# Splitting the Pool engine's row gathers of the GRU and GCN sum phases into an index copy one group ahead and two gather parts

A Trainium2 kernel in raw Bass, reviewed for correctness before it was run.

## The reference

~~~python
import numpy as np
import jax
import jax.numpy as jnp
def _softmax(x, axis=-1):
    return jax.nn.softmax(x, axis=axis)
def _gelu(x):
    return jax.nn.gelu(x, approximate=True)
def _silu(x):
    return jax.nn.silu(x)
def _sigmoid(x):
    return jax.nn.sigmoid(x)
def _layernorm(x, axis=-1, eps=1e-05):
    m = jnp.mean(x, axis=axis, keepdims=True)
    v = jnp.var(x, axis=axis, keepdims=True)
    return (x - m) / jnp.sqrt(v + eps)
def _scatter_add(tgt, idx, src, axis=0):
    return tgt.at[idx].add(src)
def _segment_sum(src, seg, n):
    return jax.ops.segment_sum(src, seg, n)
kernel_name = 'mk_gnn_preln_d4_gnn_r8_dc490e'
def setup_inputs(seed: int=0):
    np.random.seed(seed)
    _w = jnp.asarray
    def _rec_inputs():
        import jax
        import jax.numpy as jnp
        _gk = jax.random.key(seed)
        x = -0.000202 + 1 * jax.random.normal(jax.random.fold_in(_gk, 1), (12500, 128), jnp.float32)
        src = jax.random.randint(jax.random.fold_in(_gk, 2), (200000,), 0, 12500, jnp.int32)
        dst = jax.random.randint(jax.random.fold_in(_gk, 3), (200000,), 0, 12500, jnp.int32)
        _o = jnp.argsort(dst, stable=True)
        src = src[_o]
        dst = dst[_o]
        edge_attr_64 = -8.16379e-05 + 0.999858 * jax.random.normal(jax.random.fold_in(_gk, 12), (200000, 64), jnp.float32)
        edge_type_50 = jax.random.randint(jax.random.fold_in(_gk, 14), (200000,), 0, 50, jnp.int32)
        edge_type_9 = jax.random.randint(jax.random.fold_in(_gk, 15), (200000,), 0, 9, jnp.int32)
        return (x, src, dst, edge_attr_64, edge_type_50, edge_type_9)
    x, src, dst, edge_attr_64, edge_type_50, edge_type_9 = _rec_inputs()
    def _L0_gnn_setup():
        import jax, jax.numpy as jnp
        import numpy as np
        NUM_EDGE_TYPES = 8
        HIDDEN = 128
        N_NODES = 6250
        N_EDGES = 75000
        def _gru_cell(x, h, W_ih, W_hh, b_ih, b_hh):
            H = h.shape[-1]
            gi = x @ W_ih.T + b_ih
            gh = h @ W_hh.T + b_hh
            i_r, i_z, i_n = (gi[:, :H], gi[:, H:2 * H], gi[:, 2 * H:])
            h_r, h_z, h_n = (gh[:, :H], gh[:, H:2 * H], gh[:, 2 * H:])
            r = jax.nn.sigmoid(i_r + h_r)
            z = jax.nn.sigmoid(i_z + h_z)
            n = jnp.tanh(i_n + r * h_n)
            return (1.0 - z) * n + z * h
        key = jax.random.key(seed)
        ks = jax.random.split(key, 10)
        H = HIDDEN
        h = jax.random.normal(ks[0], (N_NODES, H), dtype=jnp.float32)
        edge_index = jax.random.randint(ks[1], (2, N_EDGES), 0, N_NODES, dtype=jnp.int32)
        edge_type = jax.random.randint(ks[2], (N_EDGES,), 0, NUM_EDGE_TYPES + 1, dtype=jnp.int32)
        s = 1.0 / np.sqrt(H)
        W_msg = jax.random.uniform(ks[3], (H, H), jnp.float32, -s, s)
        b_msg = jax.random.uniform(ks[4], (H,), jnp.float32, -s, s)
        edge_embed = jax.random.normal(ks[5], (NUM_EDGE_TYPES + 1, H), dtype=jnp.float32)
        W_ih = jax.random.uniform(ks[6], (3 * H, H), jnp.float32, -s, s)
        W_hh = jax.random.uniform(ks[7], (3 * H, H), jnp.float32, -s, s)
        b_ih = jax.random.uniform(ks[8], (3 * H,), jnp.float32, -s, s)
        b_hh = jax.random.uniform(ks[9], (3 * H,), jnp.float32, -s, s)
        return {'h': h, 'edge_index': edge_index, 'edge_type': edge_type, 'num_nodes': N_NODES, 'W_msg': W_msg, 'b_msg': b_msg, 'edge_embed': edge_embed, 'W_ih': W_ih, 'W_hh': W_hh, 'b_ih': b_ih, 'b_hh': b_hh}
    _L0_gnn_all = _L0_gnn_setup()
    _L0_gnn_in = {k: v for k, v in _L0_gnn_all.items() if k in ('W_msg', 'b_msg', 'edge_embed', 'W_ih', 'W_hh', 'b_ih', 'b_hh')}
    del _L0_gnn_all
    def _L1_gnn_setup():
        import jax, jax.numpy as jnp
        import numpy as np
        N_NODES = 12500
        N_EDGES = 400000
        DIM = 128
        LN_EPS = 1e-05
        key = jax.random.key(seed)
        k1, k2, k3, k4 = jax.random.split(key, 4)
        x = jax.random.normal(k1, (N_NODES, DIM), dtype=jnp.float32)
        edge_index = jax.random.randint(k2, (2, N_EDGES), 0, N_NODES, dtype=jnp.int64)
        scale = 1.0 / np.sqrt(DIM)
        W = jax.random.uniform(k3, (DIM, DIM), minval=-scale, maxval=scale, dtype=jnp.float32)
        b = jax.random.uniform(k4, (DIM,), minval=-scale, maxval=scale, dtype=jnp.float32)
        gamma = jnp.ones((DIM,), dtype=jnp.float32)
        beta = jnp.zeros((DIM,), dtype=jnp.float32)
        return {'x': x, 'edge_index': edge_index, 'W': W, 'b': b, 'gamma': gamma, 'beta': beta}
    _L1_gnn_all = _L1_gnn_setup()
    _L1_gnn_in = {k: v for k, v in _L1_gnn_all.items() if k in ('W', 'b', 'gamma', 'beta')}
    del _L1_gnn_all
    def _L2_gnn_setup():
        import jax, jax.numpy as jnp
        import numpy as np
        N_ENT = 2048
        N_REL = 50
        D = 128
        B = 4
        E = 32768
        key = jax.random.key(seed)
        k1, k2, k3, k4, k5, k6 = jax.random.split(key, 6)
        x = jax.random.normal(k1, (N_ENT, D), dtype=jnp.float32)
        bases = jax.random.normal(k2, (B, D, D), dtype=jnp.float32) * 0.05
        comps = jax.random.normal(k3, (N_REL, B), dtype=jnp.float32)
        alpha = jax.random.normal(k4, (N_REL, 1), dtype=jnp.float32)
        edge_index = jax.random.randint(k5, (2, E), 0, N_ENT, dtype=jnp.int64)
        edge_type = jax.random.randint(k6, (E,), 0, N_REL, dtype=jnp.int64)
        return {'x': x, 'bases': bases, 'comps': comps, 'alpha': alpha, 'edge_index': edge_index, 'edge_type': edge_type}
    _L2_gnn_all = _L2_gnn_setup()
    _L2_gnn_in = {k: v for k, v in _L2_gnn_all.items() if k in ('bases', 'comps', 'alpha')}
    del _L2_gnn_all
    def _L3_gnn_setup():
        import jax, jax.numpy as jnp
        import numpy as np
        N_NODES = 12500
        N_EDGES = 200000
        NDIM_IN = 128
        EDIMS = 64
        NDIM_OUT = 128
        NUM_HEADS = 4
        HEAD_DIM = NDIM_OUT // NUM_HEADS
        key = jax.random.key(seed)
        ks = jax.random.split(key, 10)
        in_dim = NDIM_IN + EDIMS
        b1 = float(np.sqrt(6.0 / (in_dim + NDIM_OUT)))
        b2 = float(np.sqrt(6.0 / (NDIM_OUT + NDIM_OUT)))
        bav = float(np.sqrt(6.0 / (NUM_HEADS + HEAD_DIM)))
        return {'nfeats': jax.random.normal(ks[0], (N_NODES, NDIM_IN), dtype=jnp.float32), 'efeats': jax.random.normal(ks[1], (N_EDGES, EDIMS), dtype=jnp.float32), 'src': jax.random.randint(ks[2], (N_EDGES,), 0, N_NODES, dtype=jnp.int32), 'dst': jax.random.randint(ks[3], (N_EDGES,), 0, N_NODES, dtype=jnp.int32), 'W_proj_w': jax.random.uniform(ks[4], (NDIM_OUT, in_dim), jnp.float32, -b1, b1), 'W_proj_b': jnp.zeros((NDIM_OUT,), jnp.float32), 'attn_vec': jax.random.uniform(ks[5], (NUM_HEADS, HEAD_DIM), jnp.float32, -bav, bav), 'W_out_w': jax.random.uniform(ks[6], (NDIM_OUT, NDIM_OUT), jnp.float32, -b2, b2), 'W_out_b': jnp.zeros((NDIM_OUT,), jnp.float32), 'ln_gamma': jnp.ones((NDIM_OUT,), jnp.float32), 'ln_beta': jnp.zeros((NDIM_OUT,), jnp.float32)}
    _L3_gnn_all = _L3_gnn_setup()
    _L3_gnn_in = {k: v for k, v in _L3_gnn_all.items() if k in ('W_proj_w', 'W_proj_b', 'attn_vec', 'W_out_w', 'W_out_b', 'ln_gamma', 'ln_beta')}
    del _L3_gnn_all
    return {'x': x, 'src': src, 'dst': dst, 'edge_attr_64': edge_attr_64, 'edge_type_50': edge_type_50, 'edge_type_9': edge_type_9, 'L0_gnn_W_msg': _L0_gnn_in['W_msg'], 'L0_gnn_b_msg': _L0_gnn_in['b_msg'], 'L0_gnn_edge_embed': _L0_gnn_in['edge_embed'], 'L0_gnn_W_ih': _L0_gnn_in['W_ih'], 'L0_gnn_W_hh': _L0_gnn_in['W_hh'], 'L0_gnn_b_ih': _L0_gnn_in['b_ih'], 'L0_gnn_b_hh': _L0_gnn_in['b_hh'], 'L1_gnn_W': _L1_gnn_in['W'], 'L1_gnn_b': _L1_gnn_in['b'], 'L1_gnn_gamma': _L1_gnn_in['gamma'], 'L1_gnn_beta': _L1_gnn_in['beta'], 'L2_gnn_bases': _L2_gnn_in['bases'], 'L2_gnn_comps': _L2_gnn_in['comps'], 'L2_gnn_alpha': _L2_gnn_in['alpha'], 'L3_gnn_W_proj_w': _L3_gnn_in['W_proj_w'], 'L3_gnn_W_proj_b': _L3_gnn_in['W_proj_b'], 'L3_gnn_attn_vec': _L3_gnn_in['attn_vec'], 'L3_gnn_W_out_w': _L3_gnn_in['W_out_w'], 'L3_gnn_W_out_b': _L3_gnn_in['W_out_b'], 'L3_gnn_ln_gamma': _L3_gnn_in['ln_gamma'], 'L3_gnn_ln_beta': _L3_gnn_in['ln_beta']}
def reference(x, src, dst, edge_attr_64, edge_type_50, edge_type_9, L0_gnn_W_msg, L0_gnn_b_msg, L0_gnn_edge_embed, L0_gnn_W_ih, L0_gnn_W_hh, L0_gnn_b_ih, L0_gnn_b_hh, L1_gnn_W, L1_gnn_b, L1_gnn_gamma, L1_gnn_beta, L2_gnn_bases, L2_gnn_comps, L2_gnn_alpha, L3_gnn_W_proj_w, L3_gnn_W_proj_b, L3_gnn_attn_vec, L3_gnn_W_out_w, L3_gnn_W_out_b, L3_gnn_ln_gamma, L3_gnn_ln_beta):
    import jax
    import jax.numpy as jnp
    def _L0_gnn_ref(h, edge_index, edge_type, num_nodes, W_msg, b_msg, edge_embed, W_ih, W_hh, b_ih, b_hh):
        import jax, jax.numpy as jnp
        import numpy as np
        NUM_EDGE_TYPES = 8
        HIDDEN = 128
        N_NODES = 6250
        N_EDGES = 75000
        def _gru_cell(x, h, W_ih, W_hh, b_ih, b_hh):
            H = h.shape[-1]
            gi = x @ W_ih.T + b_ih
            gh = h @ W_hh.T + b_hh
            i_r, i_z, i_n = (gi[:, :H], gi[:, H:2 * H], gi[:, 2 * H:])
            h_r, h_z, h_n = (gh[:, :H], gh[:, H:2 * H], gh[:, 2 * H:])
            r = jax.nn.sigmoid(i_r + h_r)
            z = jax.nn.sigmoid(i_z + h_z)
            n = jnp.tanh(i_n + r * h_n)
            return (1.0 - z) * n + z * h
        src = edge_index[0]
        dst = edge_index[1]
        src_h = h[src] @ W_msg.T + b_msg
        emb = edge_embed[jnp.clip(edge_type, 0, NUM_EDGE_TYPES)]
        msg = src_h + emb
        messages = jax.ops.segment_sum(msg, dst, num_segments=num_nodes)
        h_new = _gru_cell(messages, h[:num_nodes], W_ih, W_hh, b_ih, b_hh)
        result = jnp.zeros_like(h).at[:num_nodes].set(h_new)
        return result
    def _L1_gnn_ref(x, edge_index, W, b, gamma, beta):
        import jax, jax.numpy as jnp
        import numpy as np
        N_NODES = 12500
        N_EDGES = 400000
        DIM = 128
        LN_EPS = 1e-05
        N = x.shape[0]
        loops = jnp.arange(N, dtype=edge_index.dtype)
        row = jnp.concatenate([edge_index[0], loops])
        col = jnp.concatenate([edge_index[1], loops])
        deg = jax.ops.segment_sum(jnp.ones_like(col, dtype=x.dtype), col, num_segments=N)
        deg_inv_sqrt = jnp.where(deg > 0, jax.lax.rsqrt(jnp.maximum(deg, 1.0)), 0.0)
        norm = deg_inv_sqrt[row] * deg_inv_sqrt[col]
        msg = norm[:, None] * x[row]
        agg = jax.ops.segment_sum(msg, col, num_segments=N)
        out = agg @ W.T + b
        mean = jnp.mean(out, axis=-1, keepdims=True)
        var = jnp.mean(jnp.square(out - mean), axis=-1, keepdims=True)
        out = (out - mean) * jax.lax.rsqrt(var + LN_EPS) * gamma + beta
        return out
    def _L2_gnn_ref(x, bases, comps, alpha, edge_index, edge_type):
        import jax, jax.numpy as jnp
        import numpy as np
        N_ENT = 2048
        N_REL = 50
        D = 128
        B = 4
        E = 32768
        n = x.shape[0]
        row, col = (edge_index[0], edge_index[1])
        ones = jnp.ones(row.shape, x.dtype)
        deg = jax.ops.segment_sum(ones, row, num_segments=n)
        deg_inv = jnp.where(deg > 0, jax.lax.rsqrt(jnp.maximum(deg, 1.0)), 0.0)
        norm = deg_inv[row] * deg_inv[col]
        h_j = x[col]
        c_e = comps[edge_type]
        hj_b = c_e[:, :, None] * h_j[:, None, :]
        msg = jnp.einsum('ebd,bdf->ef', hj_b, bases)
        msg = msg * alpha[edge_type] * norm[:, None]
        out = jax.ops.segment_sum(msg, row, num_segments=n)
        return out
    def _L3_gnn_ref(nfeats, efeats, src, dst, W_proj_w, W_proj_b, attn_vec, W_out_w, W_out_b, ln_gamma, ln_beta):
        import jax, jax.numpy as jnp
        import numpy as np
        N_NODES = 12500
        N_EDGES = 200000
        NDIM_IN = 128
        EDIMS = 64
        NDIM_OUT = 128
        NUM_HEADS = 4
        HEAD_DIM = NDIM_OUT // NUM_HEADS
        N = nfeats.shape[0]
        H, D = attn_vec.shape
        x = jnp.concatenate([nfeats[src], efeats], axis=1)
        x_proj = (x @ W_proj_w.T + W_proj_b).reshape(-1, H, D)
        e = jnp.sum(x_proj * attn_vec, axis=-1)
        emax = jax.ops.segment_max(e, dst, num_segments=N)
        ex = jnp.exp(e - emax[dst])
        denom = jax.ops.segment_sum(ex, dst, num_segments=N)
        alpha = ex / denom[dst]
        m = (x_proj * alpha[:, :, None]).reshape(-1, H * D)
        h_neigh = jax.ops.segment_sum(m, dst, num_segments=N)
        h = jax.nn.relu((h_neigh + nfeats) @ W_out_w.T + W_out_b)
        mu = jnp.mean(h, axis=-1, keepdims=True)
        var = jnp.mean((h - mu) ** 2, axis=-1, keepdims=True)
        return (h - mu) * jax.lax.rsqrt(var + 1e-05) * ln_gamma + ln_beta
    edge_index = jnp.stack([src, dst])
    h = jnp.maximum(_layernorm(x, axis=-1), 0.0)
    x = x + _L0_gnn_ref(h, edge_index, edge_type_9, 12500, L0_gnn_W_msg, L0_gnn_b_msg, L0_gnn_edge_embed, L0_gnn_W_ih, L0_gnn_W_hh, L0_gnn_b_ih, L0_gnn_b_hh)
    h = jnp.maximum(_layernorm(x, axis=-1), 0.0)
    x = x + _L1_gnn_ref(h, edge_index, L1_gnn_W, L1_gnn_b, L1_gnn_gamma, L1_gnn_beta)
    h = jnp.maximum(_layernorm(x, axis=-1), 0.0)
    x = x + _L2_gnn_ref(h, L2_gnn_bases, L2_gnn_comps, L2_gnn_alpha, edge_index, edge_type_50)
    h = jnp.maximum(_layernorm(x, axis=-1), 0.0)
    x = x + _L3_gnn_ref(h, edge_attr_64, src, dst, L3_gnn_W_proj_w, L3_gnn_W_proj_b, L3_gnn_attn_vec, L3_gnn_W_out_w, L3_gnn_W_out_b, L3_gnn_ln_gamma, L3_gnn_ln_beta)
    return x
_drawn_inputs = setup_inputs
def setup_inputs(seed=0):
    import zlib
    import numpy as np
    out = dict(_drawn_inputs(seed))
    spreads = {'L1_gnn_gamma': (1.0, 0.2),
     'L1_gnn_beta': (0.0, 0.1),
     'L3_gnn_W_proj_b': (0.0, 0.1),
     'L3_gnn_W_out_b': (0.0, 0.1),
     'L3_gnn_ln_gamma': (1.0, 0.2),
     'L3_gnn_ln_beta': (0.0, 0.1)}
    factors = {'L0_gnn_b_ih': 6.321, 'L0_gnn_b_hh': 7.879}
    for name, (base, spread) in spreads.items():
        noise = np.random.default_rng([zlib.crc32(name.encode()), seed]).standard_normal(out[name].shape)
        drawn = base * np.exp(spread * noise) if base else spread * noise
        out[name] = jnp.asarray(drawn.astype(out[name].dtype))
    for name, factor in factors.items():
        out[name] = (out[name] * factor).astype(out[name].dtype)
    return out
~~~

## The kernel before

This version passed the check below.

Parts that the change does not touch are left out, as marked.

~~~python
from contextlib import ExitStack
import concourse.bass as bass
from concourse import mybir
P = 128
F = 128
J = 4
GE = P * J
W = 64
U = 4
GB = 8
R = 8
LAG = 2
DEN = 32
IB = 4
SC = 8
AB = 2
B = 2 * SC
Q = 4
COPIES = 4
T9 = 9
T50 = 50
HEADS = 4
HD = F // HEADS
ED = 64
BASES = 4
IDS = 5
EPS = 1e-5
FAR = -1.0e6
BIG = 1.0e30
ALU = mybir.AluOpType
ACT = mybir.ActivationFunctionType
AX_X = mybir.AxisListType.X
# ... lines 33 to 56 left out
WEIGHTS = {
# ... lines 58 to 61 left out
EARLY = ("msg_wT", "ih_wT", "hh_wT", "gcn_wT", "bases", "gate_b", "gcn_b", "gcn_gamma", "gcn_beta", "embed_b", "ones", "node_wT", "proj_b")
# ... lines 63 to 75 left out
def setup_phase(nc, S, a, t):
    NB, NGP, NT, N, TR = S.NB, S.NGP, S.NT, S.N, S.NR // P
# ... lines 78 to 80 left out
    CHUNKS = 4
    cuts = [full_n * q // CHUNKS for q in range(CHUNKS + 1)]
    ends = cuts[:CHUNKS] + [TR]
    with ExitStack() as c:
        sb = lambda n, s, d=F32: c.enter_context(nc.sbuf_tensor(f"setup_{n}", s, d))
        sem = lambda n: c.enter_context(nc.semaphore(n))
# ... lines 87 to 106 left out
        ps_small = c.enter_context(nc.psum_tensor("ps_small", [P, 512], F32))
        ps_base = c.enter_context(nc.psum_tensor("ps_base", [P, 512], F32))
        ps_ones = c.enter_context(nc.psum_tensor("ps_ones", [P, 512], F32))
        ps_t = [c.enter_context(nc.psum_tensor(f"ps_t{k}", [P, J, P], F32)) for k in range(2)]
# ... lines 111 to 124 left out
        ps_w = [c.enter_context(nc.psum_tensor(f"w_ps{k}", [P, 512], F32)) for k in range(2)]
        ps_head = c.enter_context(nc.psum_tensor("w_ps_head", [P, 512], F32))
# ... lines 127 to 221 left out
        def _(v):
# ... lines 223 to 304 left out
            link(v.tensor_scalar(below[:, :], cols[:, :], 0.0, unique[:, 0:1], ALU.is_lt, ALU.mult))
            link(v.tensor_tensor(t["src_i"][:, :], cols[:, :], below[:, :], ALU.add))
            link(v.tensor_scalar(part_i[:, :], t["src_i"][:, :], 7, None, ALU.arith_shift_right))
            link(v.tensor_copy(t["hi"][:, :], part_i[:, :]))
            link(v.tensor_scalar(part_i[:, :], t["src_i"][:, :], P - 1, None, ALU.bitwise_and))
            link(v.tensor_copy(t["lo"][:, :], part_i[:, :]))
            v.wait_ge(w_loaded, 16 * len(loads))
# ... lines 312 to 377 left out
def wide_turns(eng, S, t, turn, after):
# ... lines 379 to 387 left out
    with eng.Else():
        eng.nop()
def pipelined(eng, S, t, stages, in_order=None, after=None):
    turns = S.NGP // U
    wide = eng.value_load(t["wide"][0:1, 0:1], min_val=0, max_val=1)
    last = max(1, -(-max(ahead for ahead, _ in stages) // U))
    last = min(last, turns)
    def step(i, s):
        for ahead, stage in stages:
# ... lines 397 to 399 left out
    with eng.If(wide > 0):
        with eng.Fori(0, turns) as i:
            with eng.Fori(0, S.NWIN) as w:
                for s in range(U):
                    for stage in in_order or [stage for _, stage in stages]:
                        stage(i, w + i * S.NWIN, w, s)
        if after is not None:
            after(turns * S.NWIN)
    with eng.Else():
        for s in range(-max(ahead for ahead, _ in stages), 0):
            step(0, s)
        if turns > last:
            with eng.Fori(0, turns - last) as i:
                for s in range(U):
                    step(i, s)
        for i in range(turns - last, turns):
            for s in range(U):
                step(i, s)
        if after is not None:
            after(turns)
def with_nodes(eng, S, t, stages, nodes, in_order=None, after=None):
    bodies = S.NGP // GB
    ahead_most = max([ahead for ahead, _ in stages], default=0)
    at_most = max([at for at, _ in nodes], default=0)
    last = -(-ahead_most // GB)
    wide = eng.value_load(t["wide"][0:1, 0:1], min_val=0, max_val=1)
    def step(i, s):
# ... lines 427 to 437 left out
    with eng.If(wide > 0):
        with eng.Fori(0, bodies) as i:
            with eng.Fori(0, S.NWIN) as w:
                for s in range(GB):
                    for stage in in_order or [stage for _, stage in stages]:
                        stage(i, w + i * S.NWIN, w, s)
        if nodes:
# ... lines 445 to 449 left out
    with eng.Else():
# ... lines 451 to 453 left out
        for i in range(min(lead, bodies)):
            for s in range(GB):
                step(i, s)
        end = min(bodies - last, S.PAIRS + LAG + min(0, min(at for at, _ in nodes) // GB)) if nodes else bodies - last
        if end > lead:
            with eng.Fori(lead, end) as i:
# ... lines 460 to 465 left out
        if after is not None:
            after(bodies)
def wide_only(eng, S, t, before, in_order, after=None):
    turns = S.NGP // U
    wide = eng.value_load(t["wide"][0:1, 0:1], min_val=0, max_val=1)
    with eng.If(wide > 0):
        before()
        with eng.Fori(0, turns) as i:
            with eng.Fori(0, S.NWIN) as w:
                for s in range(U):
                    for stage in in_order:
                        stage(i, w + i * S.NWIN, w, s)
        if after is not None:
            after(turns * S.NWIN)
    with eng.Else():
        eng.nop()
def narrow_only(eng, S, t, before, stages, nodes=(), after=None):
    turns, per_body = -(-S.NGP // B), B // GB
    ahead_most = max(ahead for ahead, _ in stages)
    at_most = max([at for at, _ in nodes], default=0)
    last = min(turns, -(-ahead_most // B) + 1)
    lead = -(-(LAG + at_most // GB + 1) // per_body) if nodes else 0
    ends = max(turns, -(-(S.PAIRS + LAG + at_most // GB) // per_body)) if nodes else turns
# ... lines 489 to 499 left out
    with eng.If(wide > 0):
        eng.nop()
    with eng.Else():
        before()
        for s in range(-ahead_most, 0):
            step(0, s)
        for i in range(min(lead, turns - last)):
            for s in range(B):
                step(i, s)
        if turns - last > lead:
            with eng.Fori(lead, turns - last) as i:
                for s in range(B):
                    step(i, s)
        for i in range(turns - last, ends):
            for s in range(B):
                step(i, s)
        if after is not None:
            after()
def window_start(eng, S, t, g, w):
    if w is None:
        return eng.value_load(t["base"][0:1, ds(g, 1)], min_val=0, max_val=S.N - 1)
    return w * W
def one_hot(v, t, out, g, w, op=ALU.is_equal, columns=None):
    rel = bcast(t["dst_rel"][:, ds(g * J, J)], 2, W)
    window = bcast(t["iota"][:, 0:W] if columns is None else columns[:, 0:W], 1, J)
    if w is None:
        return v.tensor_tensor(out, rel, window, op)
    return v.scalar_tensor_tensor(out, rel, t["win0"][:, ds(w, 1)], window, ALU.subtract, op)
def tiles_of(table, at, n):
    return table.rearrange("(n p) f -> p n f", p=P)[:, ds(at, n), :]
def sum_gru_phase(nc, S, t):
    NGP, NR, PAIRS = S.NGP, S.NR, S.PAIRS
    both = t["big"]
    HI = S.NT
    with ExitStack() as c:
        sb = lambda n, s, d=F32: c.enter_context(nc.sbuf_tensor(f"L0_{n}", s, d))
        sem = lambda n: c.enter_context(nc.semaphore(f"L0_{n}"))
        ps = lambda n, s=[P, 512]: c.enter_context(nc.psum_tensor(f"L0_{n}", s, F32))
        slot = sb("slot", [P, R, J], I32)
        rows = sb("rows", [P, R, J, F])
        onehot = sb("onehot", [P, U, J, W])
# ... lines 541 to 546 left out
        ps_sum, ps_hist = [ps(f"sum{k}") for k in range(2)], ps("hist")
        idx_ready, multiplied, made, added = sem("idx_ready"), sem("multiplied"), sem("made"), sem("added")
        gathered = [sem(f"gathered{k}") for k in range(R)]
        start, cleared, prep, counts, x_copied = sem("start"), sem("cleared"), sem("prep"), sem("counts"), sem("x_copied")
        real = S.NG
        empty = lambda i, w, s: w is None and isinstance(i, int) and i * GB + s >= real
        h_a, h_b, x_b = sb("h_a", [P, 2, F]), sb("h_b", [P, 2, F]), sb("x_b", [P, 2, F])
        sums = sb("sums", [P, 2, 2 * P])
# ... lines 555 to 564 left out
        CA, C, PADS = 6, 21, NR // P - 2 * PAIRS
        block = c.enter_context(nc.Block())
        @block.sync
        def _(sp):
            sp.dma_start(type9[:, :], t["T9"]).then_inc(prep, 16)
            full_n = S.N // P * P
            flat = lambda a: a[0:full_n, :].rearrange("(p n) f -> p (n f)", p=P)
            sp.dma_start(flat(t["X0"]), flat(t["x"])).then_inc(x_copied, 16)
            if full_n < S.N:
                sp.dma_start(t["X0"][full_n:S.N, :], t["x"][full_n:S.N, :]).then_inc(x_copied, 16)
            sp.wait_ge(start, 3)
            if S.N < 2 * PAIRS * P:
                sp.dma_start(t["X0"][S.N:2 * PAIRS * P, :], zeros[0:2 * PAIRS * P - S.N, 0:F]).then_inc(x_copied, 16)
            n = 0
            for k in range(COPIES):
                flat = t["scat"][k].rearrange("(p n) f -> p (n f)", p=P)
                for q in range(16):
                    sp.dma_start(flat[:, q * (S.NR // 16):(q + 1) * (S.NR // 16)], zeros[:, 0:S.NR // 16]).then_inc(cleared, 16)
                    n += 16
            none = zeros[:, 0:F].rearrange("p (n f) -> p n f", f=F)
            for q in range(PADS):
                sp.dma_start(tiles_of(t["H1"], 2 * PAIRS + q, 1), none).then_inc(h_out, 16)
                sp.dma_start(tiles_of(t["X1"], 2 * PAIRS + q, 1), none).then_inc(x_out, 16)
            sp.wait_ge(x_copied, 16 * (1 + (full_n < S.N) + (S.N < 2 * PAIRS * P)))
            def load_turning(m, groups):
                sp.wait_ge(turned, m + 1)
                sp.dma_start(h_a[:, :, :], tiles_of(t["H0"], m * 2, 2)).then_inc(h_in, 16)
            def load_mixing(m, groups):
                sp.wait_ge(dv, m * C + C)
                sp.nop(nofuse=True)
                sp.dma_start(h_b[:, :, :], tiles_of(t["H0"], m * 2, 2)).then_inc(b_in, 16)
                sp.dma_start(x_b[:, :, :], tiles_of(t["X0"], m * 2, 2)).then_inc(b_in, 16)
            def store_x(m, groups):
                sp.wait_ge(dv, m * C + C + 10)
                sp.nop(nofuse=True)
                sp.dma_start(tiles_of(t["X1"], m * 2, 2), x1[:, :, :]).then_inc(x_out, 16)
            def store_h(m, groups):
                sp.wait_ge(acted, m * CA + CA)
                sp.nop(nofuse=True)
                sp.dma_start(tiles_of(t["H1"], m * 2, 2), h1[:, :, :]).then_inc(h_out, 16)
            with_nodes(sp, S, t, [], [(0, load_turning), (4, load_mixing), (12, store_x), (14, store_h)])
            sp.wait_ge(cleared, n)
            sp.wait_ge(x_out, (PAIRS + PADS) * 16)
            sp.wait_ge(h_out, (PAIRS + PADS) * 16)
        @block.gpsimd
        def _(pool):
            def gather(i, r, w, s):
                k = s % R
                if empty(i, w, s):
                    return
                pool.wait_ge(multiplied, r * GB + s + 1)
                pool.tensor_copy(slot[:, k, :], t["src_i"][:, ds((i * GB + s) * J, J)]).then_inc(idx_ready, 1)
                pool.wait_ge(idx_ready, r * GB + s + 1)
                pool.nop(nofuse=True)
                for j in range(J):
                    pool.indirect_dma_start(rows[:, k, j, :], None, t["H0"],
                                            bass.IndirectOffsetOnAxis(ap=slot[:, k, j:j + 1], axis=0)
                                            ).then_inc(gathered[k], 16)
            with_nodes(pool, S, t, [(0, gather)], [])
        @block.scalar
        def _(act):
            act.sem_inc(copied, 2)
            def stage_sums(m, groups):
                act.wait_ge(added, groups + 2)
                act.wait_ge(gated, m + 1)
                act.activation(sums[:, :, :], both[:, :, ds(m * (2 * P), 2 * P)], ACT.Copy).then_inc(staged, 1)
            def copy_turned(m, groups):
                act.wait_ge(turned, m + 2)
                act.wait_ge(gated, m + 1)
                act.activation(hT[:, :], ps_h[:, 0:2 * P], ACT.Copy).then_inc(copied, 1)
            def copy_message(m, groups):
                act.wait_ge(messaged, m + 1)
                act.activation(msgT[:, :], ps_msg[:, 0:2 * P], ACT.Copy).then_inc(copied, 1)
            def sigmoids(m, groups):
                act.wait_ge(dv, m * C + C + 2)
                act.activation(rz[:, :, :], gates[:, :, 0:2 * F], ACT.Sigmoid).then_inc(acted, 1)
            def tanhs(m, groups):
                act.wait_ge(dv, m * C + C + 4)
                act.activation(n_out[:, :, :], cand[:, :, :], ACT.Tanh).then_inc(acted, 1)
            def roots(m, groups):
                act.wait_ge(dv, m * C + C + 17)
                act.activation(var[:, :], var[:, :], ACT.Sqrt).then_inc(acted, 1)
                act.activation(deg[:, :], deg[:, :], ACT.Sqrt).then_inc(acted, 1)
            def normed(m, groups):
                act.wait_ge(dv, m * C + 2 * C)
                act.wait_ge(h_out, (m + PADS) * 16)
                for k in range(2):
                    act.activation(h1[:, k, :], x1[:, k, :], ACT.Relu, bias=mean[:, k:k + 1], scale=var[:, k:k + 1]).then_inc(acted, 1)
            with_nodes(act, S, t, [],
                       [(0, stage_sums), (1, copy_turned), (2, copy_message), (6, sigmoids), (8, tanhs), (11, roots), (13, normed)])
        @block.vector
        def _(v):
            v.memset(both[:, :, :], 0.0).then_inc(added, 1)
            for k in range(2):
                v.memset(ps_sum[k][:, :], 0.0).then_inc(counts, 1)
            v.memset(none[:, :], 0.0).then_inc(counts, 1)
            v.tensor_copy(ps_columns[:, 0:P], t["iota"][:, :]).then_inc(start, 1)
            v.memset(t["dinv_in"][:, :], 0.0).then_inc(start, 1)
            v.memset(zeros[:, :], 0.0).then_inc(start, 1)
            v.sem_inc(added, 1)
            v.sem_inc(dv, C)
            v.wait_ge(prep, 16)
            v.wait_ge(start, 3)
            def make_hots(i, r, w, s):
                n, g, k = r * GB + s, i * GB + s, s % U
                v.wait_ge(multiplied, n + 1 + R - U)
                one_hot(v, t, onehot[:, k, :, :], g, w, columns=ps_columns)
                v.tensor_tensor(kind[:, k, :, :], bcast(type9[:, ds(g * J, J)], 2, T9),
# ... lines 673 to 681 left out
            def add(i, r, w, s):
                n = r * GB + s
                at = window_start(v, S, t, i * GB + s, w)
                v.wait_ge(multiplied, n + R + 1)
                v.wait_ge(added, n + 2)
                v.tensor_tensor(both[:, :, ds(at, W)], both[:, :, ds(at, W)],
# ... lines 688 to 713 left out
            def scales(m, groups):
# ... lines 715 to 719 left out
                link(v.scalar_tensor_tensor(mean[:, :], mean[:, :], -1.0, var[:, :], ALU.mult, ALU.mult))
            with_nodes(v, S, t, [(3, make_hots), (0, add)],
                       [(5, add_bias), (7, candidate), (9, mix), (10, spread), (12, scales)])
            v.wait_ge(counts, 4)
            v.tensor_copy(t["deg_src"][:, :], ps_hist[:, 0:HI]).then_inc(counts, 1)
        @block.tensor
        def _(pe):
            pe.sem_inc(multiplied, R)
            pe.wait_ge(counts, 3)
            pe.matmul(ps_hist[:, 0:HI], none[:, :], none[:, 0:HI], start=True, stop=False, skip_group_check=True)
            pe.sem_inc(turned, 1)
            pe.sem_inc(gated, 1)
            def multiply(i, r, w, s):
                n, k, q = r * GB + s, s % U, s % R
                pe.wait_ge(made, n + 1)
                pe.wait_ge(added, n + 1)
                pe.wait_ge(gathered[q], r * (16 * J) + 16 * J * (not empty(i, w, s)))
                for j in range(J):
                    pe.matmul(ps_sum[s % 2][:, 0:W], rows[:, q, j, :], onehot[:, k, j, :], start=(j == 0), stop=(j == J - 1))
                for j in range(J):
                    pe.matmul(ps_sum[s % 2][DEN * j:DEN * j + T9, W:2 * W], kind[:, k, j, :], halves[:, k, j, :, 1], start=True, stop=True)
                for j in range(J):
                    mm = pe.matmul(ps_hist[:, 0:HI], lo_hot[:, k, j, :], hi_hot[:, k, j, :],
                                   start=False, stop=False, skip_group_check=True)
                mm.then_inc(multiplied, 1)
            def turn(m, groups):
                pe.wait_ge(h_in, m * 16 + 16)
# ... lines 747 to 756 left out
            def gate(k, m):
# ... lines 758 to 761 left out
                pe.matmul(ps_g[:, k, 3 * F:4 * F], h, t["hh_wT"][:, 2 * F:3 * F], start=True, stop=True)
                return pe.matmul(ps_h[:, 2 * P + k:2 * P + k + 1], kinds[:, k * P:(k + 1) * P], t["ones"][:, :], start=True, stop=True)
            def gate_first(m, groups):
                pe.wait_ge(copied, m * 2 + 4)
                pe.wait_ge(dv, m * C + 2)
                gate(0, m)
            def gate_second(m, groups):
                gate(1, m).then_inc(gated, 1)
            with_nodes(pe, S, t, [(0, multiply)], [(0, turn), (1, message), (3, gate_first), (4, gate_second)])
            pe.matmul(ps_hist[:, 0:HI], none[:, :], none[:, 0:HI], start=False, stop=True,
                      skip_group_check=True).then_inc(counts, 1)
# ... lines 773 to 781 left out
def sum_gcn_phase(nc, S, t):
    NGP, NT, NR, PAIRS = S.NGP, S.NT, S.NR, S.PAIRS
    acc = t["big"]
    with ExitStack() as c:
        sb = lambda n, s, d=F32: c.enter_context(nc.sbuf_tensor(f"L1_{n}", s, d))
        sem = lambda n: c.enter_context(nc.semaphore(f"L1_{n}"))
        ps = lambda n: c.enter_context(nc.psum_tensor(f"L1_{n}", [P, 512], F32))
        slot = sb("slot", [P, R, J], I32)
        rows = sb("rows", [P, R, J, F])
        onehot = sb("onehot", [P, U, J, W])
# ... lines 792 to 799 left out
        ps_sum = [ps(f"sum{k}") for k in range(2)]
        ps_src, ps_coef, ps_columns = ps("ps_src"), ps("ps_coef"), ps("ps_columns")
        PREP = 12
        idx_ready, multiplied, made, added = sem("idx_ready"), sem("multiplied"), sem("made"), sem("added")
        gathered = [sem(f"gathered{k}") for k in range(R)]
        idx_out = sem("idx_out")
        consts, prep, spread, hot, coeffed, copied, dv = (
            sem(n) for n in ("consts", "prep", "spread", "hot", "coeffed", "copied", "dv"))
        ids_in, coef_out = [sem(f"ids_in{k}") for k in range(2)], [sem(f"coef_out{k}") for k in range(2)]
        h_n, x_n, aggs, x2, h2 = sb("h_n", [P, 2, F]), sb("x_n", [P, 2, F]), sb("aggs", [P, 2 * P]), sb("x2", [P, 2, F]), sb("h2", [P, 2, F])
        hT, prod, zeros = sb("hT", [P, 2 * P]), sb("prod", [P, 2, BASES * F]), sb("zeros", [P, 1, BASES * F])
        stats, mean, var, tmp, deg = sb("stats", [P, 2, 6]), sb("mean", [P, 2]), sb("var", [P, 2]), sb("tmp", [P, 2]), sb("deg", [P, NT])
        ps_a, ps_h2, ps_b = ps("ps_a"), ps("ps_h2"), ps("ps_b")
        h_in, x_out, hb_out, degrees = sem("h_in"), sem("x_out"), sem("hb_out"), sem("degrees")
        mixed, based, rooted, finished, node_dv = (sem(n) for n in ("mixed", "based", "rooted", "finished", "node_dv"))
        C, CF, PADS = 30, 5, NR // P - 2 * PAIRS
        block = c.enter_context(nc.Block())
        @block.sync
        def _(sp):
            sp.wait_ge(degrees, 2)
            for q in range(PADS):
                sp.dma_start(tiles_of(t["HB"], 2 * PAIRS + q, 1), zeros[:, :, :]).then_inc(hb_out, 16)
                sp.dma_start(tiles_of(t["X2"], 2 * PAIRS + q, 1), zeros[:, :, 0:F]).then_inc(x_out, 16)
            def load_ids(i, r, w, s):
                if s % IB == 0:
                    k = s // IB
                    sp.wait_ge(spread, r * GB + s + 1)
                    sp.wait_ge(hot, r * GB + s + 1)
                    sp.nop(nofuse=True)
                    sp.dma_start(types[:, k, :, :], bcast(t["rows"][ds(i * GB + s, IB), IDS - 1, :], 0, T50)).then_inc(ids_in[k], 16)
                    sp.dma_start(id_rows[:, k, :, :], t["rows"][ds(i * GB + s, IB), 0:IDS, :].rearrange("a m e -> m a e")
                                 ).then_inc(ids_in[k], 16)
            with_nodes(sp, S, t, [(0, load_ids)], [])
            sp.wait_ge(prep, PREP)
            sp.dma_start(t["IDX"], idx[:, :]).then_inc(idx_out, 16)
            sp.wait_ge(idx_out, 16)
        @block.gpsimd
        def _(pool):
            pool.memset(before[:, :], 1.0).then_inc(consts, 1)
            pool.wait_ge(consts, 1)
            pool.affine_select(out=before[:, :], in_=before[:, :], compare_op=ALU.is_gt, fill=0.0, base=0,
                               pattern=[[-1, P]], channel_multiplier=1).then_inc(consts, 1)
            def gather(i, r, w, s):
                k = s % R
                pool.wait_ge(multiplied, r * GB + s + 1)
                pool.tensor_copy(slot[:, k, :], t["src_i"][:, ds((i * GB + s) * J, J)]).then_inc(idx_ready, 1)
                pool.wait_ge(idx_ready, r * GB + s + 1)
                pool.nop(nofuse=True)
                for j in range(J):
                    pool.indirect_dma_start(rows[:, k, j, :], None, t["H1"],
                                            bass.IndirectOffsetOnAxis(ap=slot[:, k, j:j + 1], axis=0)
                                            ).then_inc(gathered[k], 16)
            with_nodes(pool, S, t, [(0, gather)], [])
        @block.scalar
        def _(act):
            for k in range(2):
                act.dma_start(coef[:, k, 0, :], t["rows"][0, 0:1, :].broadcast_to([3 * BASES, GE])).then_inc(coef_out[k], 16)
            act.wait_ge(degrees, 3)
            act.activation(deg[:, :], deg[:, :], ACT.Sqrt).then_inc(degrees, 1)
            act.sem_inc(finished, CF)
            def store_coefficients(i, r, w, s):
                n, k = r * GB + s, s // IB
                act.wait_ge(coeffed, n + 3)
                if s % IB == 0:
                    act.wait_ge(coef_out[k], r * 16 + 16)
                act.activation(coef[:, k, s % IB, :], ps_coef[0:3 * BASES, :], ACT.Copy).then_inc(copied, 1)
                if s % IB == IB - 1:
                    act.wait_ge(copied, n + 2)
                    act.dma_start(t["rows"][ds(i * GB + (s - IB + 1), IB), IDS:, :].rearrange("a m e -> m a e"), coef[:, k, :, :]
                                  ).then_inc(coef_out[k], 16)
            def root_first(m, groups):
                act.wait_ge(node_dv, m * C + C + 12)
                act.activation(var[:, :], var[:, :], ACT.Sqrt).then_inc(rooted, 1)
            def root_second(m, groups):
                act.wait_ge(node_dv, m * C + C + 27)
                act.activation(var[:, :], var[:, :], ACT.Sqrt).then_inc(rooted, 1)
            def normed(m, groups):
                act.wait_ge(node_dv, m * C + 2 * C)
                act.wait_ge(based, m * 3 + 1)
                for k in range(2):
                    act.activation(h2[:, k, :], x2[:, k, :], ACT.Relu, bias=mean[:, k:k + 1], scale=var[:, k:k + 1]).then_inc(finished, 1)
            def copy_turned(m, groups):
                act.wait_ge(based, m * 3 + 4)
                act.activation(hT[:, :], ps_h2[:, 0:2 * P], ACT.Copy).then_inc(finished, 1)
            def copy_first(m, groups):
                act.wait_ge(based, m * 3 + 5)
                act.wait_ge(hb_out, (m + PADS) * 16)
                act.activation(prod[:, 0, :], ps_b[:, :], ACT.Copy).then_inc(finished, 1)
            def copy_second(m, groups):
                act.wait_ge(based, m * 3 + 6)
                act.activation(prod[:, 1, :], ps_b[:, :], ACT.Copy).then_inc(finished, 1)
            def load_nodes(m, groups):
                act.wait_ge(node_dv, m * C + 20)
                act.dma_start(h_n[:, :, :], tiles_of(t["H1"], m * 2, 2)).then_inc(h_in, 16)
                act.dma_start(x_n[:, :, :], tiles_of(t["X1"], m * 2, 2)).then_inc(h_in, 16)
# ... lines 895 to 900 left out
            def after(turns):
# ... lines 902 to 904 left out
                act.wait_ge(hb_out, (PAIRS + PADS) * 16)
            with_nodes(act, S, t, [(0, store_coefficients)],
                       [(-1, load_nodes), (4, root_first), (7, root_second), (7, store_x), (9, normed), (11, copy_turned), (13, copy_first),
                        (15, copy_second), (15, store_products)], after=after)
        @block.vector
        def _(v):
# ... lines 911 to 914 left out
            prepare = Link(v, prep)
            prepare(v.tensor_copy(src_f[:, :], t["src_i"][:, :]), False)
            prepare(v.tensor_scalar(trash[:, :], t["pcol"][:, :], float(S.NP), None, ALU.add), False)
            M17, id17 = IDS + 3 * BASES, t["ident"][0:IDS + 3 * BASES, :]
# ... lines 919 to 940 left out
            def make_hots(i, r, w, s):
                n, g = r * GB + s, i * GB + s
                v.wait_ge(multiplied, n + 1 + R - U)
                one_hot(v, t, onehot[:, s % U, :, :], g, w, columns=ps_columns).then_inc(made, 1)
            def find_repeats(i, r, w, s):
# ... lines 946 to 955 left out
            def add(i, r, w, s):
                n = r * GB + s
                at = window_start(v, S, t, i * GB + s, w)
                v.wait_ge(multiplied, n + R + 1)
                v.wait_ge(added, n + 3)
                v.tensor_tensor(acc[:, ds(at, W)], acc[:, ds(at, W)], ps_sum[s % 2][:, 0:W], ALU.add).then_inc(added, 1)
# ... lines 962 to 991 left out
            def scales(m, groups):
# ... lines 993 to 996 left out
                link(v.scalar_tensor_tensor(mean[:, :], mean[:, :], -1.0, var[:, :], ALU.mult, ALU.mult), False)
            with_nodes(v, S, t, [(3, make_hots), (1, find_repeats), (0, add)],
                       [(1, add_own), (3, scale), (5, norm), (6, spread_second), (8, scales)],
                       after=lambda turns: v.wait_ge(dv, turns * (3 * GB) + 3))
# ... lines 1001 to 1005 left out
        def _(pe):
            pe.sem_inc(multiplied, R)
            pe.wait_ge(dv, 3)
            pe.sem_inc(spread, IB + 1)
# ... lines 1010 to 1017 left out
            def find_coefficients(i, r, w, s):
                n = r * GB + s
                pe.wait_ge(hot, n + IB + 2)
                pe.wait_ge(copied, n + 1)
                pe.nop(nofuse=True)
                pe.matmul(ps_coef[0:3 * BASES, :], t["relation"][0:T50, :], type_hot[:, s % 2, :], start=True, stop=True).then_inc(coeffed, 1)
            def multiply(i, r, w, s):
# ... lines 1025 to 1028 left out
                for j in range(J):
                    mm = pe.matmul(ps_sum[s % 2][:, 0:W], rows[:, k, j, :], onehot[:, s % U, j, :], start=(j == 0), stop=(j == J - 1))
                mm.then_inc(multiplied, 1)
            def turn(m, groups):
                pe.wait_ge(h_in, m * 32 + 32)
# ... lines 1034 to 1050 left out
            def base_second(m, groups):
                pe.wait_ge(finished, m * CF + CF + 4)
                pe.matmul(ps_b[:, :], hT[:, P:2 * P], t["bases"][:, :], start=True, stop=True).then_inc(based, 1)
            with_nodes(pe, S, t, [(1, spread_ids), (0, find_coefficients), (0, multiply)],
                       [(0, turn), (2, mix), (10, turn_normed), (12, base_first), (14, base_second)])
def relation_project_phase(nc, S, t):
    TURNS, WD, DEPTH, SLOTS = S.NTP // Q, F + HEADS, 3, 3
    extra = S.NR // P - S.NTP
    with ExitStack() as c:
        sb = lambda n, s, d=F32: c.enter_context(nc.sbuf_tensor(f"rel_{n}", s, d))
        sem = lambda n: c.enter_context(nc.semaphore(f"rel_{n}"))
        ps = lambda n, s: c.enter_context(nc.psum_tensor(f"rel_{n}", s, F32))
# ... lines 1063 to 1071 left out
        HALF, C, CA = COPIES // 2, 2 + 2 * Q + 7, Q + 2
        E = C + Q // 2 + 2
# ... lines 1074 to 1158 left out
def relation_phase(nc, S, t):
    NGP, R2, R4 = S.NGP, 2, 4
    ROWS = IDS + 3 * BASES
    real = S.NG
    with ExitStack() as c:
        sb = lambda n, s, d=F32: c.enter_context(nc.sbuf_tensor(f"msg_{n}", s, d))
        sem = lambda n: c.enter_context(nc.semaphore(f"msg_{n}"))
        ps = lambda n, s: c.enter_context(nc.psum_tensor(f"msg_{n}", s, F32))
# ... lines 1167 to 1199 left out
        def _(pool):
# ... lines 1201 to 1205 left out
            def scatter(i, r, w, s):
                k = s % R2
                if w is None and isinstance(i, int) and i * U + s >= real:
                    return
                pool.wait_ge(out_copied, r * U + s + 1 + R2)
                pool.nop(nofuse=True)
                for j in range(J):
                    pool.wait_ge(landed[j], (r * U + s) * 16 + 32)
# ... lines 1214 to 1216 left out
            def after(turns):
                empty = NGP - real if turns * U == NGP else 0
                for j in range(J):
                    pool.wait_ge(landed[j], (turns * U - empty) * 16 + 32)
            pipelined(pool, S, t, [(0, scatter)], after=after)
        @block.scalar
# ... lines 1223 to 1306 left out
def wide_logit_phase(nc, S, attr, t):
    full, rest = S.E // GE, S.E % GE
    CA = 7
    with ExitStack() as c:
        sb = lambda n, s, d=F32: c.enter_context(nc.sbuf_tensor(f"log_{n}", s, d))
        given = iter(t["sems"][0:20])
        sem = lambda n: next(given)
        ps = lambda n, s: c.enter_context(nc.psum_tensor(f"log_{n}", s, F32))
# ... lines 1315 to 1357 left out
        def _(pool):
            def gather(i, r, w, s):
                pool.wait_ge(idx_ready, r * U + s + 1)
                pool.nop(nofuse=True)
                for j in range(J):
# ... lines 1363 to 1367 left out
        def _(act):
# ... lines 1369 to 1373 left out
            edges = t["edges"].rearrange("(g p j) f -> g p (j f)", p=P, j=J)
            def give_indices(i, r, w, s):
                act.wait_ge(projected, r * U + s + 1)
                act.activation(slot[:, s, :], t["src_i"][:, ds((i * U + s) * J, J)], ACT.Copy).then_inc(idx_ready, 1)
            def copy_attributes(i, r, w, s):
                n = r * U + s
# ... lines 1380 to 1470 left out
def wide_attention_phase(nc, S, t):
    H4 = J * HEADS
    with ExitStack() as c:
        sb = lambda n, s, d=F32: c.enter_context(nc.sbuf_tensor(f"att_{n}", s, d))
        given = iter(t["sems"][20:40])
        sem = lambda n: next(given)
        ps = lambda n: [c.enter_context(nc.psum_tensor(f"att_{n}{k}", [P, 512], F32)) for k in range(2)]
# ... lines 1478 to 1485 left out
        ps_most = c.enter_context(nc.psum_tensor("att_ps_most", [P, 512], F32))
        ps_sum = c.enter_context(nc.psum_tensor("att_ps_sum", [P, 512], F32))
# ... lines 1488 to 1617 left out
def soft_phase(nc, S, attr, t, y):
    full, rest = S.E // GE, S.E % GE
    SH, FH = SC * HEADS, F + HEADS
    real = S.NG
    with ExitStack() as c:
        sb = lambda n, s, d=F32: c.enter_context(nc.sbuf_tensor(f"soft_{n}", s, d))
        given = iter(t["sems"])
        sem = lambda n: next(given)
        ps = lambda n: c.enter_context(nc.psum_tensor(f"soft_{n}", [P, 512], F32))
# ... lines 1627 to 1656 left out
        C = 20
# ... lines 1658 to 1710 left out
        def _(pool):
            def gather(i, s):
                if isinstance(i, int) and i * B + s >= real:
                    return
                pool.wait_ge(idx_ready, i * B + s + 1)
                pool.wait_ge(x_made, i * B + s + 1 + B - SC)
                pool.nop(nofuse=True)
# ... lines 1718 to 1723 left out
        def _(act):
# ... lines 1725 to 1728 left out
            def copy_attributes(i, s):
# ... lines 1730 to 1732 left out
                act.activation(atT[:, k, :], ps_at[:, k * J * ED:(k + 1) * J * ED], ACT.Copy).then_inc(at_copied, 1)
            def give_indices(i, s):
                act.wait_ge(x_made, i * B + s + 1)
                act.activation(slot[:, s, :], t["src_i"][:, ds((i * B + s) * J, J)], ACT.Copy).then_inc(idx_ready, 1)
            def gather_keys(i, s):
                if s % SC == SC - 1:
# ... lines 1739 to 1847 left out
        def _(v):
            CH = 6
# ... lines 1850 to 1972 left out
def output_phase(nc, S, t, y):
    TURNS = S.NTP // Q
    full, rest = S.N // P, S.N % P
    acc, den = t["big"][:, 0, :], t["big"][:, 1, :]
    with ExitStack() as c:
        sb = lambda n, s, d=F32: c.enter_context(nc.sbuf_tensor(f"out_{n}", s, d))
        sem = lambda n: c.enter_context(nc.semaphore(f"out_{n}"))
        ps = lambda n, s: c.enter_context(nc.psum_tensor(f"out_{n}", s, F32))
# ... lines 1981 to 2076 left out
NAMES = ["x", "src", "dst", "edge_attr_64", "edge_type_50", "edge_type_9", "L0_gnn_W_msg", "L0_gnn_b_msg",
# ... lines 2078 to 2081 left out
def build_program(nc, a, out, kind="Internal"):
    S = Shapes(a["x"].shape[0], a["src"].shape[0])
    dram = lambda n, s, d=F32: nc.dram_tensor(n, s, d, kind=kind).ap()
# ... lines 2085 to 2101 left out
    with ExitStack() as c:
        sb = lambda n, s, d=F32: c.enter_context(nc.sbuf_tensor(n, s, d))
# ... lines 2104 to 2113 left out
        t["sems"] = [c.enter_context(nc.semaphore(f"edges{k}")) for k in range(40)]
# ... lines 2115 to 2118 left out
        own = lambda n, s, d=F32: early.enter_context(nc.sbuf_tensor(n, s, d))
# ... lines 2120 to 2128 left out
        with nc.sbuf_tensor("sums_a", [P, 2, S.NR], F32) as t["big"]:
            sum_gru_phase(nc, S, t)
        with nc.sbuf_tensor("sums_c", [P, S.NR], F32) as big:
# ... lines 2132 to 2136 left out
        with nc.sbuf_tensor("sums_b", [P, 2, S.NR], F32) as t["big"]:
            with nc.sbuf_tensor("logits", [P, S.NGP * J * HEADS], F32) as t["logits"]:
# ... lines 2139 to 2143 left out
def kernel(**inputs):
# ... lines 2145 to 2150 left out
    for name in NAMES:
        a = _np.ascontiguousarray(inputs[name])
        arrays[f"in_{name}_dram"] = a
        args[name] = nc.dram_tensor(f"in_{name}_dram", a.shape, _mybir.dt.from_np(a.dtype), kind="ExternalInput").ap()
    out = nc.dram_tensor("out_0_dram", args["x"].shape, F32, kind="ExternalOutput").ap()
# ... lines 2156 to 2159 left out
~~~

## The change

The index copy for a group used to sit directly in front of that group's four indirect DMAs, so Pool waited on its own copy for every group. The change prepares the indices of the next group between the third and fourth gather of the current one, so the copy's latency hides behind descriptor generation. `with_nodes` runs `give_indices` one step ahead in the narrow path, and `in_order` keeps the plain order in the wide path. The same split is made in both sum phases.

~~~diff
--- before.py
+++ after.py
@@ -607,21 +607,29 @@
             sp.wait_ge(x_out, (PAIRS + PADS) * 16)
             sp.wait_ge(h_out, (PAIRS + PADS) * 16)
         @block.gpsimd
         def _(pool):
-            def gather(i, r, w, s):
+            def give_indices(i, r, w, s):
+                pool.wait_ge(multiplied, r * GB + s + 1)
+                pool.tensor_copy(slot[:, s % R, :], t["src_i"][:, ds((i * GB + s) * J, J)]).then_inc(idx_ready, 1)
+            def fetch(i, r, w, s, first, last):
                 k = s % R
-                if empty(i, w, s):
-                    return
-                pool.wait_ge(multiplied, r * GB + s + 1)
-                pool.tensor_copy(slot[:, k, :], t["src_i"][:, ds((i * GB + s) * J, J)]).then_inc(idx_ready, 1)
-                pool.wait_ge(idx_ready, r * GB + s + 1)
-                pool.nop(nofuse=True)
-                for j in range(J):
+                for j in range(first, last):
                     pool.indirect_dma_start(rows[:, k, j, :], None, t["H0"],
                                             bass.IndirectOffsetOnAxis(ap=slot[:, k, j:j + 1], axis=0)
                                             ).then_inc(gathered[k], 16)
-            with_nodes(pool, S, t, [(0, gather)], [])
+            def gather_first(i, r, w, s):
+                if empty(i, w, s):
+                    return
+                pool.wait_ge(idx_ready, r * GB + s + 1)
+                pool.nop(nofuse=True)
+                fetch(i, r, w, s, 0, J - 1)
+            def gather_last(i, r, w, s):
+                if empty(i, w, s):
+                    return
+                fetch(i, r, w, s, J - 1, J)
+            with_nodes(pool, S, t, [(0, gather_first), (1, give_indices), (0, gather_last)], [],
+                       in_order=[give_indices, gather_first, gather_last])
         @block.scalar
         def _(act):
             act.sem_inc(copied, 2)
             def stage_sums(m, groups):
@@ -838,19 +846,25 @@
             pool.memset(before[:, :], 1.0).then_inc(consts, 1)
             pool.wait_ge(consts, 1)
             pool.affine_select(out=before[:, :], in_=before[:, :], compare_op=ALU.is_gt, fill=0.0, base=0,
                                pattern=[[-1, P]], channel_multiplier=1).then_inc(consts, 1)
-            def gather(i, r, w, s):
+            def give_indices(i, r, w, s):
+                pool.wait_ge(multiplied, r * GB + s + 1)
+                pool.tensor_copy(slot[:, s % R, :], t["src_i"][:, ds((i * GB + s) * J, J)]).then_inc(idx_ready, 1)
+            def fetch(i, r, w, s, first, last):
                 k = s % R
-                pool.wait_ge(multiplied, r * GB + s + 1)
-                pool.tensor_copy(slot[:, k, :], t["src_i"][:, ds((i * GB + s) * J, J)]).then_inc(idx_ready, 1)
-                pool.wait_ge(idx_ready, r * GB + s + 1)
-                pool.nop(nofuse=True)
-                for j in range(J):
+                for j in range(first, last):
                     pool.indirect_dma_start(rows[:, k, j, :], None, t["H1"],
                                             bass.IndirectOffsetOnAxis(ap=slot[:, k, j:j + 1], axis=0)
                                             ).then_inc(gathered[k], 16)
-            with_nodes(pool, S, t, [(0, gather)], [])
+            def gather_first(i, r, w, s):
+                pool.wait_ge(idx_ready, r * GB + s + 1)
+                pool.nop(nofuse=True)
+                fetch(i, r, w, s, 0, J - 1)
+            def gather_last(i, r, w, s):
+                fetch(i, r, w, s, J - 1, J)
+            with_nodes(pool, S, t, [(0, gather_first), (1, give_indices), (0, gather_last)], [],
+                       in_order=[give_indices, gather_first, gather_last])
         @block.scalar
         def _(act):
             for k in range(2):
                 act.dma_start(coef[:, k, 0, :], t["rows"][0, 0:1, :].broadcast_to([3 * BASES, GE])).then_inc(coef_out[k], 16)
~~~

## The check

The check is the build for the chip, then a run in the instruction-level simulator with its race detector on. The run must end, and the outputs must be finite and agree with the reference within bounds. The ways it can end:

A. it passes
B. a data race: two accesses to the same memory (SBUF, PSUM or DRAM) that nothing orders, a PSUM bank conflict among them
C. a semaphore race: a wait that different increments can meet, or an increment or clear that is not ordered with a wait and can change what the wait sees
D. deadlock or hang: instructions wait on each other for ever, whether the build finds the cycle, the simulator stops, or the run times out
E. NaN or inf turns up in an output or on the way
F. wrong values: finite, but they differ from the reference by more than the check allows
G. a read of memory that was never written or still holds another tile's data, or an access out of bounds
H. the build refuses the kernel: no space, an operand or instruction that the hardware rules do not allow, or a check of the builder such as low-precision accumulation
I. the chip stops the program with an error

## The review, before the run

**Loop shape, the place of least trust.** `with_nodes` computes `last = -(-ahead_most // GB)`, and without nodes `end = bodies - last`. The old Pool list `[(0, gather)]` gave `last = 0`, so every body ran inside `eng.Fori(lead, end)` with `i` a loop value. The new list holds `(1, give_indices)`, so `last = 1`. The final body is now unrolled with a Python int for `i`.

In the GRU phase this matters because of `empty = lambda i, w, s: w is None and isinstance(i, int) and i * GB + s >= real`. E = 200000 and GE = 512 give 390 full groups and a rest of 320 edges, so `real = S.NG` should be 391. NGP must be a multiple of GB = 8, so 392, and `bodies = 49`. Group 391 is body 48, s = 7, and it is the one empty group.

- Before: on Pool body 48 was dynamic, `empty` was False, and group 391 was gathered.
- After: on Pool body 48 is the int 48, and 48*8 + 7 = 391 >= 391. `gather_first` and `gather_last` both return without issuing a DMA.

**The consumer.** PE is unchanged: `with_nodes(pe, S, t, [(0, multiply)], [(0, turn), ...])`. Its `ahead_most` is 0, so `last = 0`. With 98 node tiles PAIRS = 49, and `end = min(49, 49 + 2 + 0) = 49`. Body 48 is therefore still dynamic on PE, where `empty` is False.

PE executes `pe.wait_ge(gathered[q], r * (16 * J) + 16 * J * (not empty(i, w, s)))` with r = 48 and q = 7, which asks for 48*64 + 64 = 3136. Since R = GB = 8, `gathered[7]` receives 64 per body from s = 7 only. Bodies 0 to 47 give 3072, and nothing adds the last 64.

PE stops there. `multiplied` then stays one short, so the vector engine's final `add` waits for ever, and so do the node stages that depend on it. The old version's passing also argues that PE is dynamic there. Had PE skipped the wait while Pool still gathered, the matmul would have raced the DMA into `rows[:, 7]`.

The body of `step` and the unrolled tail of `with_nodes` are not shown. The vector engine's `(3, make_hots)` already relies on int bodies with a bound check, so a tail with an int `i` is the natural reading.

**Wide path.** Here `w` is not None, so `empty` is always False. The order give, first, last matches the old sequence. With about 32 destination nodes per group of 512 sorted edges against W = 64, this data should take the narrow path.

**`slot` reuse, safe.** `give_indices` for group n waits `multiplied >= n + 1`. With the initial `pe.sem_inc(multiplied, R)` this means groups up to n-8 are multiplied. PE waited for all gathers of n-8 before that, so both the index reads and `rows[:, n % 8]` are free. The copy for n+1 writes a different slot from the one `gather_last` of n reads.

**`idx_ready` counts, safe.** Group n+1's copy is issued after `gather_first(n)` has waited, so n+1 is exactly the count of copies so far. Empty groups now increment it too, and no later wait is disturbed.

**Wait added in front of `gather_last`, safe.** `give_indices(n+1)` needs only group n-7 multiplied. That group's gathers are all issued earlier, so no cycle arises from the reordering.

**`gathered` order, safe.** Three DMAs plus one still total 64 per group. PE waits for the full 64.

**GCN phase, safe.** Its gathers have no `empty` test, so the unrolled last body still gathers group 391 and the counts stay as before.

**Shapes, values, build.** `src_i` is written over its whole width by setup, so the copy for the empty group reads defined data. Operands and dtypes are unchanged. No PSUM operand moves.

Chances: A 9%, B 3%, C 2%, D 82%, E 1%, F 1%, G 1%, H 1%, I 0%.

Forecast: D

## The result

The version deadlocked.

~~~text
DeadlockException: Deadlock detected!
simulate(): machine quiescent with 37 timeline(s) still parked — deadlock:
  core 0 I-1637: parked on SemWait { wait: SyncWait { sync_type: semaphore, id: 162, ant_name: Some("L0_added"), wait_mode: sem_ge_imm, wait_value: Some(394), wait_reg: None }, receive_overhead_ns: 4 }
  core 0 I-3247: parked on SemWait { wait: SyncWait { sync_type: semaphore, id: 160, ant_name: Some("L0_multiplied"), wait_mode: sem_ge_imm, wait_value: Some(400), wait_reg: None }, receive_overhead_ns: 11 }
  core 0 I-4017: parked on DeviceAcquire { device: Engine { engine: PE, component: WAIT_STAGE }, role: OTHER, parts: DeviceParts { mask: 65535, mode: 0 } }
  core 0 I-4017: parked on SemWait { wait: SyncWait { sync_type: semaphore, id: 170, ant_name: Some("L0_gathered7"), wait_mode: sem_ge_reg, wait_value: None, wait_reg: Some("PE_tmp_3856") }, receive_overhead_ns: 29 }
  core 0 I-4018: parked on DeviceAcquire { device: Engine { engine: PE, component: WAIT_STAGE }, role: OTHER, parts: DeviceParts { mask: 65535, mode: 0 } }
  core 0 I-4019: parked on DeviceAcquire { device: Engine { engine: PE, component: WAIT_STAGE }, role: OTHER, parts: DeviceParts { mask: 65535, mode: 0 } }
  core 0 I-4020: parked on DeviceAcquire { device: Engine { engine: PE, component: WAIT_STAGE }, role: OTHER, parts: DeviceParts { mask: 65535, mode: 0 } }
  core 0 I-4021: parked on DeviceAcquire { device: Engine { engine: PE, component: WAIT_STAGE }, role: OTHER, parts: DeviceParts { mask: 65535, mode: 0 } }
  core 0 I-4022: parked on DeviceAcquire { device: Engine { engine: PE, component: WAIT_STAGE }, role: OTHER, parts: DeviceParts { mask: 65535, mode: 0 } }
  core 0 I-4023: parked on DeviceAcquire { device: Engine { engine: PE, component: WAIT_STAGE }, role: OTHER, parts: DeviceParts { mask: 65535, mode: 0 } }
  core 0 I-4024: parked on DeviceAcquire { device: Engine { engine: PE, component: WAIT_STAGE }, role: OTHER, parts: DeviceParts { mask: 65535, mode: 0 } }
  core 0 I-4089: parked on SemWait { wait: SyncWait { sync_type: semaphore, id: 96, ant_name: Some("barrier_Pool_Activation_PE_DVE_SP_gather"), wait_mode: sem_ge_imm, wait_value: Some(4), wait_reg: None }, receive_overhead_ns: 8 }
~~~

## The repair

A later version passed the same check. Against the failing version:

~~~diff
--- before.py
+++ after.py
@@ -612,26 +612,22 @@
                 pool.wait_ge(multiplied, r * GB + s + 1)
                 pool.tensor_copy(slot[:, s % R, :], t["src_i"][:, ds((i * GB + s) * J, J)]).then_inc(idx_ready, 1)
             def fetch(i, r, w, s, first, last):
                 k = s % R
                 for j in range(first, last):
                     pool.indirect_dma_start(rows[:, k, j, :], None, t["H0"],
                                             bass.IndirectOffsetOnAxis(ap=slot[:, k, j:j + 1], axis=0)
                                             ).then_inc(gathered[k], 16)
             def gather_first(i, r, w, s):
-                if empty(i, w, s):
-                    return
                 pool.wait_ge(idx_ready, r * GB + s + 1)
                 pool.nop(nofuse=True)
                 fetch(i, r, w, s, 0, J - 1)
             def gather_last(i, r, w, s):
-                if empty(i, w, s):
-                    return
                 fetch(i, r, w, s, J - 1, J)
             with_nodes(pool, S, t, [(0, gather_first), (1, give_indices), (0, gather_last)], [],
                        in_order=[give_indices, gather_first, gather_last])
         @block.scalar
         def _(act):
             act.sem_inc(copied, 2)
             def stage_sums(m, groups):
                 act.wait_ge(added, groups + 2)
                 act.wait_ge(gated, m + 1)
~~~

## Which parts matter

Each of these was run through the same check:

- only the part of the repair at lines 621 to 622 (from `if empty(i, w, s):`) of the failing version: deadlocked, as before
- only the part of the repair at lines 627 to 628 (from `if empty(i, w, s):`) of the failing version: failed with a data race ("RaceCondition: Single-core race (core 0) / READ(L0_slot) without proper synchronization with prior op WRITE(L0_slot) which is Pool instruction #1973, but this READ is only synchronized with Pool instructions through #1968. / Prior Instruction I-1484 :  PL TensorCopy wait:S[L0_multiplied]>=392 out=[dt.int32@L0_slot_set+28:[[32, 128], [1, 4]]] in=[dt.int32@src_i_set+1564:[[1568, 128], [1, 4]]]  update:S[L0_idx_ready]++1")

## Why

The fault is a disagreement between two engines about which groups are empty. It comes from the stage list `with_nodes(pool, S, t, [(0, gather_first), (1, give_indices), (0, gather_last)], [],` meeting the two `if empty(i, w, s):` returns of the GRU phase.

`empty` is true only when `isinstance(i, int)` holds, so it depends on whether a body is unrolled. `with_nodes` computes `last = -(-ahead_most // GB)`. The old Pool list had only offset 0, so `last` was 0. The offset 1 of `give_indices` makes it 1.

With 200000 edges and 512 per group, `S.NG` should be 391. NGP is 392, which the race message confirms: `src_i` has a row of 1568 = 392 * 4 elements. That is 49 bodies of `GB = 8`. Pool's loop therefore used to run through body 48, and its end is now `bodies - last` = 48, which leaves body 48 out. Body 48 falls into the tail, with `i` a Python int. Group 48 * 8 + 7 = 391 is then empty for Pool, and neither gather part issues a DMA.

PE's list is still `[(0, multiply)]` with `last = 0`, and its loop end is min(49, 49 + 2) = 49. Body 48 stays in the loop, `empty` is False, and PE waits for `gathered[7]` to reach 48 * 64 + 64 = 3136. Bodies 0 to 47 supply 3072. The tool shows this wait on `L0_gathered7` as `sem_ge_reg`, which fits a loop value on PE. It does not print the value.

In code order, Pool has already passed the place where it would have issued the four DMAs of group 391, and PE stands at the wait in front of that group's matmuls. PE waits for Pool, and Pool has nothing left to issue. The other waits follow from this:

- `L0_multiplied` >= 400 fits the vector engine's `v.wait_ge(multiplied, n + R + 1)` with n = 391. The count is 8 + 391 = 399.
- `L0_added` >= 394 fits `act.wait_ge(added, groups + 2)` with `groups` = 392. The count is 2 + 391 = 393.
- The `WAIT_STAGE` entries are on PE: one carries the number of the blocked instruction itself, I-4017, and the others are I-4018 to I-4024, the numbers after it.

The repair deletes both returns, so Pool gathers group 391 again, as it did in the earlier version. This is a cure: the 64 increments that PE waits for are really delivered, and `rows[:, 7]` is written before it is read.

The runs of parts show that both deletions are needed. Deleting only the return at lines 621 to 622 issues three DMAs. That brings `gathered[7]` to 3072 + 48 = 3120, still short of 3136, and the run deadlocked as before.

Deleting only the return at lines 627 to 628 issues the fourth DMA without the `pool.wait_ge(idx_ready, ...)` that `gather_first` carries for both parts. The fourth DMA then reads the index with no wait for the copy. The message names that copy: `src_i` offset 1564 = 391 * 4 and `slot` offset 28 = 7 * 4, which is group 391 in slot 7. By the counts this variant would also have left `gathered[7]` at 3088, but the race was reported first.

The place of the copy between the two gather parts, the `in_order` list and the whole GCN edit have nothing to do with the fault. The repair leaves them as they are. The GCN gathers have no `empty` test.

The tail of `with_nodes` and the body of `step` are left out above. That the tail passes an int is inferred from the loops that are shown and agrees with all three failures. Whether giving PE the same notion of an empty group would also work is not run.

## On a chip

Yes: PE would wait for ever on a semaphore count that no DMA delivers, and the run would end in a timeout. This rests on the code's counts and on the Trainium skill, "Debugging Trainium Hangs", which lists unsatisfiable semaphore waits among the causes of kernel hangs.

## The review in hindsight

The review was right, and the deciding step was to compute `last = -(-ahead_most // GB)` for the old and the new Pool list and then again for PE. That showed body 48 unrolled on Pool and still in the loop on PE, so `empty` gave different answers for group 391. The stalled wait on `gathered[7]` and the stalled vector `add` match the tool's parked waits; the tool does not print the counts 3072 and 3136. It also separated the GCN phase correctly by noting that its gathers have no `empty` test.

One line is inexact. Under `idx_ready` it says "Empty groups now increment it too", as if that were new. By its own account body 48 was dynamic on Pool before, and group 391 is the only empty group, so its copy was already counted. Nothing in the verdict depends on this.

It left open how the tail of `with_nodes` passes `i`, which those left-out lines would settle, and said so.

## What to carry to other kernels

When a predicate tests whether a loop index is a Python int, its answer can change with the unrolling, so check that every engine that shares the predicate gets the same answer for each trip. Adding a stage with a look-ahead can move an engine's last body from the loop into the tail. After such a change, evaluate the predicate for producer and consumer on the last body and compare the DMA increments with the wait value. When one operation is split into two stages, a skip in only one of them can leave the count short or drop the wait that both rely on, as the two partial repairs showed.
